# Weighted one-hot selectors of the first scatter-add loop built one turn ahead, between the window accumulations

A Trainium2 kernel in raw Bass, reviewed for correctness before it was run.

## The reference

~~~python
import numpy as np
import jax
import jax.numpy as jnp
def _softmax(x, axis=-1):
    return jax.nn.softmax(x, axis=axis)
def _gelu(x):
    return jax.nn.gelu(x, approximate=True)
def _silu(x):
    return jax.nn.silu(x)
def _sigmoid(x):
    return jax.nn.sigmoid(x)
def _layernorm(x, axis=-1, eps=1e-05):
    m = jnp.mean(x, axis=axis, keepdims=True)
    v = jnp.var(x, axis=axis, keepdims=True)
    return (x - m) / jnp.sqrt(v + eps)
def _scatter_add(tgt, idx, src, axis=0):
    return tgt.at[idx].add(src)
def _segment_sum(src, seg, n):
    return jax.ops.segment_sum(src, seg, n)
kernel_name = 'mk_gnn_ffn_d1_gnn_r8_4cca5f'
def setup_inputs(seed: int=0):
    np.random.seed(seed)
    _w = jnp.asarray
    def _rec_inputs():
        import jax
        import jax.numpy as jnp
        _gk = jax.random.key(seed)
        x = -0.0002117 + 1 * jax.random.normal(jax.random.fold_in(_gk, 1), (6250, 256), jnp.float32)
        src = jax.random.randint(jax.random.fold_in(_gk, 2), (100000,), 0, 6250, jnp.int32)
        dst = jax.random.randint(jax.random.fold_in(_gk, 3), (100000,), 0, 6250, jnp.int32)
        _o = jnp.argsort(dst, stable=True)
        src = src[_o]
        dst = dst[_o]
        edge_weight = jax.random.uniform(jax.random.fold_in(_gk, 12), (100000,), jnp.float32, 0.0, 1)
        return (x, src, dst, edge_weight)
    x, src, dst, edge_weight = _rec_inputs()
    def _L0_gnn_setup():
        import jax, jax.numpy as jnp
        import numpy as np
        BN_EPS = 1e-05
        IDX = np.array([[0, 1, 2, 3, 4, 5, 6, 7], [1, 0, 3, 2, 5, 4, 7, 6], [2, 3, 0, 1, 6, 7, 4, 5], [3, 2, 1, 0, 7, 6, 5, 4], [4, 5, 6, 7, 0, 1, 2, 3], [5, 4, 7, 6, 1, 0, 3, 2], [6, 7, 4, 5, 2, 3, 0, 1], [7, 6, 5, 4, 3, 2, 1, 0]], dtype=np.int32)
        SIGN = np.array([[1, 1, 1, 1, 1, 1, 1, 1], [1, -1, 1, -1, 1, -1, -1, 1], [1, -1, -1, 1, 1, 1, -1, -1], [1, 1, -1, -1, 1, -1, 1, -1], [1, -1, -1, -1, -1, 1, 1, 1], [1, 1, -1, 1, -1, -1, -1, 1], [1, 1, 1, -1, -1, 1, -1, -1], [1, -1, 1, 1, -1, -1, 1, -1]], dtype=np.float32)
        def make_octonion_mul(kernel):
            in8, out = kernel.shape
            out8 = out // 8
            a = kernel.reshape(in8, 8, out8).transpose(1, 0, 2)
            blocks = jnp.asarray(SIGN)[:, :, None, None] * a[jnp.asarray(IDX)]
            return jnp.transpose(blocks, (1, 2, 0, 3)).reshape(8 * in8, out)
        key = jax.random.key(seed)
        ks = jax.random.split(key, 5)
        N, E, D_IN, D_OUT = (12500, 400000, 256, 256)
        stdv = float(np.sqrt(6.0 / (D_IN // 8 + D_OUT)))
        return {'x': jax.random.normal(ks[0], (N, D_IN), dtype=jnp.float32), 'weight': jax.random.uniform(ks[1], (D_IN // 8, D_OUT), dtype=jnp.float32, minval=-stdv, maxval=stdv), 'gamma': jnp.ones((D_OUT,), dtype=jnp.float32), 'beta': jnp.zeros((D_OUT,), dtype=jnp.float32), 'edge_weight': jax.random.uniform(ks[2], (E,), dtype=jnp.float32), 'edge_src': jax.random.randint(ks[3], (E,), 0, N, dtype=jnp.int32), 'edge_dst': jax.random.randint(ks[4], (E,), 0, N, dtype=jnp.int32)}
    _L0_gnn_all = _L0_gnn_setup()
    _L0_gnn_in = {k: v for k, v in _L0_gnn_all.items() if k in ('weight', 'gamma', 'beta')}
    del _L0_gnn_all
    def _L0_ffn_setup():
        import jax, jax.numpy as jnp
        import numpy as np
        B, N, D = (16, 512, 256)
        NUM_EXPERTS, TOP_K, HEADS = (4, 2, 4)
        N_EDGES = 131072
        LN_EPS = 1e-05
        def _layernorm(x, g, b):
            mu = x.mean(-1, keepdims=True)
            var = ((x - mu) ** 2).mean(-1, keepdims=True)
            return (x - mu) * jax.lax.rsqrt(var + LN_EPS) * g + b
        def _forward(x, edge_index, W_gat, att_src, att_dst, b_gat, ln_gamma, ln_beta, W1, b1, W2, b2):
            Bc, Nc, Dc = x.shape
            M = Bc * Nc
            x_flat = x.reshape(M, Dc)
            h = (x_flat @ W_gat).reshape(M, HEADS, NUM_EXPERTS)
            loops = jnp.arange(M, dtype=edge_index.dtype)
            src = jnp.concatenate([edge_index[0], loops])
            dst = jnp.concatenate([edge_index[1], loops])
            a_src = (h * att_src).sum(-1)
            a_dst = (h * att_dst).sum(-1)
            e = jax.nn.leaky_relu(a_src[src] + a_dst[dst], negative_slope=0.2)
            e_max = jax.ops.segment_max(e, dst, num_segments=M)
            ee = jnp.exp(e - e_max[dst])
            denom = jax.ops.segment_sum(ee, dst, num_segments=M)
            alpha = ee / (denom[dst] + 1e-16)
            msg = h[src] * alpha[:, :, None]
            agg = jax.ops.segment_sum(msg, dst, num_segments=M).reshape(M, HEADS * NUM_EXPERTS) + b_gat
            scores = _layernorm(agg, ln_gamma, ln_beta).reshape(M, HEADS, NUM_EXPERTS).mean(1)
            scores = scores.reshape(Bc, Nc, NUM_EXPERTS)
            topk_s, topk_i = jax.lax.top_k(scores, TOP_K)
            w = jax.nn.softmax(topk_s, axis=-1)
            out = jnp.zeros_like(x)
            for ei in range(NUM_EXPERTS):
                g = jnp.where(topk_i == ei, w, 0.0).sum(-1)
                hh = jax.nn.gelu(x @ W1[ei] + b1[ei], approximate=False)
                out = out + g[..., None] * (hh @ W2[ei] + b2[ei])
            return out
        key = jax.random.key(seed)
        ks = jax.random.split(key, 8)
        s = 0.05
        return {'x': jax.random.normal(ks[0], (B, N, D), jnp.float32), 'W_gat': jax.random.normal(ks[1], (D, HEADS * NUM_EXPERTS), jnp.float32) * s, 'att_src': jax.random.normal(ks[2], (HEADS, NUM_EXPERTS), jnp.float32) * s, 'att_dst': jax.random.normal(ks[3], (HEADS, NUM_EXPERTS), jnp.float32) * s, 'b_gat': jnp.zeros((HEADS * NUM_EXPERTS,), jnp.float32), 'ln_gamma': jnp.ones((HEADS * NUM_EXPERTS,), jnp.float32), 'ln_beta': jnp.zeros((HEADS * NUM_EXPERTS,), jnp.float32), 'W1': jax.random.normal(ks[4], (NUM_EXPERTS, D, 2 * D), jnp.float32) * s, 'b1': jnp.zeros((NUM_EXPERTS, 2 * D), jnp.float32), 'W2': jax.random.normal(ks[5], (NUM_EXPERTS, 2 * D, D), jnp.float32) * s, 'b2': jnp.zeros((NUM_EXPERTS, D), jnp.float32), 'edge_index': jax.random.randint(ks[6], (2, N_EDGES), 0, B * N, jnp.int32)}
    _L0_ffn_all = _L0_ffn_setup()
    _L0_ffn_in = {k: v for k, v in _L0_ffn_all.items() if k in ('W_gat', 'att_src', 'att_dst', 'b_gat', 'ln_gamma', 'ln_beta', 'W1', 'b1', 'W2', 'b2', 'edge_index')}
    del _L0_ffn_all
    return {'x': x, 'src': src, 'dst': dst, 'edge_weight': edge_weight, 'L0_gnn_weight': _L0_gnn_in['weight'], 'L0_gnn_gamma': _L0_gnn_in['gamma'], 'L0_gnn_beta': _L0_gnn_in['beta'], 'L0_ffn_W_gat': _L0_ffn_in['W_gat'], 'L0_ffn_att_src': _L0_ffn_in['att_src'], 'L0_ffn_att_dst': _L0_ffn_in['att_dst'], 'L0_ffn_b_gat': _L0_ffn_in['b_gat'], 'L0_ffn_ln_gamma': _L0_ffn_in['ln_gamma'], 'L0_ffn_ln_beta': _L0_ffn_in['ln_beta'], 'L0_ffn_W1': _L0_ffn_in['W1'], 'L0_ffn_b1': _L0_ffn_in['b1'], 'L0_ffn_W2': _L0_ffn_in['W2'], 'L0_ffn_b2': _L0_ffn_in['b2'], 'L0_ffn_edge_index': _L0_ffn_in['edge_index']}
def reference(x, src, dst, edge_weight, L0_gnn_weight, L0_gnn_gamma, L0_gnn_beta, L0_ffn_W_gat, L0_ffn_att_src, L0_ffn_att_dst, L0_ffn_b_gat, L0_ffn_ln_gamma, L0_ffn_ln_beta, L0_ffn_W1, L0_ffn_b1, L0_ffn_W2, L0_ffn_b2, L0_ffn_edge_index):
    import jax
    import jax.numpy as jnp
    def _L0_gnn_ref(x, weight, gamma, beta, edge_weight, edge_src, edge_dst):
        import jax, jax.numpy as jnp
        import numpy as np
        BN_EPS = 1e-05
        IDX = np.array([[0, 1, 2, 3, 4, 5, 6, 7], [1, 0, 3, 2, 5, 4, 7, 6], [2, 3, 0, 1, 6, 7, 4, 5], [3, 2, 1, 0, 7, 6, 5, 4], [4, 5, 6, 7, 0, 1, 2, 3], [5, 4, 7, 6, 1, 0, 3, 2], [6, 7, 4, 5, 2, 3, 0, 1], [7, 6, 5, 4, 3, 2, 1, 0]], dtype=np.int32)
        SIGN = np.array([[1, 1, 1, 1, 1, 1, 1, 1], [1, -1, 1, -1, 1, -1, -1, 1], [1, -1, -1, 1, 1, 1, -1, -1], [1, 1, -1, -1, 1, -1, 1, -1], [1, -1, -1, -1, -1, 1, 1, 1], [1, 1, -1, 1, -1, -1, -1, 1], [1, 1, 1, -1, -1, 1, -1, -1], [1, -1, 1, 1, -1, -1, 1, -1]], dtype=np.float32)
        def make_octonion_mul(kernel):
            in8, out = kernel.shape
            out8 = out // 8
            a = kernel.reshape(in8, 8, out8).transpose(1, 0, 2)
            blocks = jnp.asarray(SIGN)[:, :, None, None] * a[jnp.asarray(IDX)]
            return jnp.transpose(blocks, (1, 2, 0, 3)).reshape(8 * in8, out)
        N = x.shape[0]
        hamilton = make_octonion_mul(weight)
        support = x @ hamilton
        msgs = edge_weight[:, None] * support[edge_src]
        out = jax.ops.segment_sum(msgs, edge_dst, num_segments=N)
        mean = jnp.mean(out, axis=0)
        var = jnp.var(out, axis=0)
        out = (out - mean) * jax.lax.rsqrt(var + BN_EPS) * gamma + beta
        return jnp.tanh(out)
    def _L0_ffn_ref(x, W_gat, att_src, att_dst, b_gat, ln_gamma, ln_beta, W1, b1, W2, b2, edge_index):
        import jax, jax.numpy as jnp
        import numpy as np
        B, N, D = (16, 512, 256)
        NUM_EXPERTS, TOP_K, HEADS = (4, 2, 4)
        N_EDGES = 131072
        LN_EPS = 1e-05
        def _layernorm(x, g, b):
            mu = x.mean(-1, keepdims=True)
            var = ((x - mu) ** 2).mean(-1, keepdims=True)
            return (x - mu) * jax.lax.rsqrt(var + LN_EPS) * g + b
        def _forward(x, edge_index, W_gat, att_src, att_dst, b_gat, ln_gamma, ln_beta, W1, b1, W2, b2):
            Bc, Nc, Dc = x.shape
            M = Bc * Nc
            x_flat = x.reshape(M, Dc)
            h = (x_flat @ W_gat).reshape(M, HEADS, NUM_EXPERTS)
            loops = jnp.arange(M, dtype=edge_index.dtype)
            src = jnp.concatenate([edge_index[0], loops])
            dst = jnp.concatenate([edge_index[1], loops])
            a_src = (h * att_src).sum(-1)
            a_dst = (h * att_dst).sum(-1)
            e = jax.nn.leaky_relu(a_src[src] + a_dst[dst], negative_slope=0.2)
            e_max = jax.ops.segment_max(e, dst, num_segments=M)
            ee = jnp.exp(e - e_max[dst])
            denom = jax.ops.segment_sum(ee, dst, num_segments=M)
            alpha = ee / (denom[dst] + 1e-16)
            msg = h[src] * alpha[:, :, None]
            agg = jax.ops.segment_sum(msg, dst, num_segments=M).reshape(M, HEADS * NUM_EXPERTS) + b_gat
            scores = _layernorm(agg, ln_gamma, ln_beta).reshape(M, HEADS, NUM_EXPERTS).mean(1)
            scores = scores.reshape(Bc, Nc, NUM_EXPERTS)
            topk_s, topk_i = jax.lax.top_k(scores, TOP_K)
            w = jax.nn.softmax(topk_s, axis=-1)
            out = jnp.zeros_like(x)
            for ei in range(NUM_EXPERTS):
                g = jnp.where(topk_i == ei, w, 0.0).sum(-1)
                hh = jax.nn.gelu(x @ W1[ei] + b1[ei], approximate=False)
                out = out + g[..., None] * (hh @ W2[ei] + b2[ei])
            return out
        return _forward(x, edge_index, W_gat, att_src, att_dst, b_gat, ln_gamma, ln_beta, W1, b1, W2, b2)
    x = x + _L0_gnn_ref(_layernorm(x, axis=-1), L0_gnn_weight, L0_gnn_gamma, L0_gnn_beta, edge_weight, src, dst)
    x = x + _L0_ffn_ref(_layernorm(x, axis=-1)[None], L0_ffn_W_gat, L0_ffn_att_src, L0_ffn_att_dst, L0_ffn_b_gat, L0_ffn_ln_gamma, L0_ffn_ln_beta, L0_ffn_W1, L0_ffn_b1, L0_ffn_W2, L0_ffn_b2, L0_ffn_edge_index)[0]
    return x
_drawn_inputs = setup_inputs
def setup_inputs(seed=0):
    import zlib
    import numpy as np
    out = dict(_drawn_inputs(seed))
    spreads = {'L0_gnn_gamma': (1.0, 0.2),
     'L0_gnn_beta': (0.0, 0.1),
     'L0_ffn_b_gat': (0.0, 0.1),
     'L0_ffn_ln_gamma': (1.0, 0.2),
     'L0_ffn_ln_beta': (0.0, 0.1),
     'L0_ffn_b1': (0.0, 0.1),
     'L0_ffn_b2': (0.0, 0.1)}
    factors = {}
    for name, (base, spread) in spreads.items():
        noise = np.random.default_rng([zlib.crc32(name.encode()), seed]).standard_normal(out[name].shape)
        drawn = base * np.exp(spread * noise) if base else spread * noise
        out[name] = jnp.asarray(drawn.astype(out[name].dtype))
    for name, factor in factors.items():
        out[name] = (out[name] * factor).astype(out[name].dtype)
    return out
~~~

## The kernel before

This version passed the check below.

Parts that the change does not touch are left out, as marked.

~~~python
import concourse.bass as bass
import concourse.mybir as mybir
from contextlib import ExitStack, contextmanager
P = 128
IDX = [[0, 1, 2, 3, 4, 5, 6, 7], [1, 0, 3, 2, 5, 4, 7, 6], [2, 3, 0, 1, 6, 7, 4, 5], [3, 2, 1, 0, 7, 6, 5, 4],
       [4, 5, 6, 7, 0, 1, 2, 3], [5, 4, 7, 6, 1, 0, 3, 2], [6, 7, 4, 5, 2, 3, 0, 1], [7, 6, 5, 4, 3, 2, 1, 0]]
SIGN = [[1, 1, 1, 1, 1, 1, 1, 1], [1, -1, 1, -1, 1, -1, -1, 1], [1, -1, -1, 1, 1, 1, -1, -1],
        [1, 1, -1, -1, 1, -1, 1, -1], [1, -1, -1, -1, -1, 1, 1, 1], [1, 1, -1, 1, -1, -1, -1, 1],
        [1, 1, 1, -1, -1, 1, -1, -1], [1, -1, 1, 1, -1, -1, 1, -1]]
BIG = 1e30
EPS = 1e-5
class Chain:
    def __init__(self, eng, sem):
        self.eng, self.sem, self.base, self.n, self.turn = eng, sem, 0, 0, None
    def value(self):
        return self.base + self.n if self.turn is None else self.turn + (self.base + self.n)
    def __call__(self, ins):
        self.mark(ins)
        self.wait()
    def mark(self, ins):
        ins.then_inc(self.sem, 1)
        self.n += 1
# ... lines 23 to 32 left out
def gnn_moe(nc, x, src, dst, edge_weight, gnn_w, gnn_gamma, gnn_beta, w_gat, att_src, att_dst, b_gat,
            ln_gamma, ln_beta, w1, b1, w2, b2, edge_index, out):
    f32, bf16, i32, u32 = mybir.dt.float32, mybir.dt.bfloat16, mybir.dt.int32, mybir.dt.uint32
    ALU, ACT, AX = mybir.AluOpType, mybir.ActivationFunctionType, mybir.AxisListType
    N, D = x.shape
    NT = -(-N // P)
    NP = NT * P
    LAST = N - (NT - 1) * P
    E1 = src.shape[0]
    FULL = E1 // P
    REST = E1 - FULL * P
    ROWB = -(-(FULL + 1 + NT + 1) // P)
    STEPS = FULL + 1 + NT
    HS = 13
    TURNS = 32
    assert TURNS * 2 * HS >= STEPS and (TURNS + 1) * 2 * HS <= ROWB * P
    E2 = edge_index.shape[1]
    RUN = E2 // P
    GT = 4
    HT = 16
    RT = RUN // (2 * HT)
    assert RT == TURNS and RUN % (2 * HT) == 0
    CH = 2 * HT
    NE, FF = w1.shape[0], w1.shape[2]
    H = w_gat.shape[1] // NE
    HE = H * NE
    KD = D // P
    MF = FF // P
    TB = 2 * P
    FT = NP // TB
    assert FT * TB + P == NP and FT < TURNS and FT % 2 == 0
    LOADS = 7
    LN = NT // LOADS
    CT = 3
    LAG = 3
    N0 = CT + 2
    N1 = N0 + (NT - 1) // 2
    W = HE + 2 * H
    LF = H + HE
    SINK = E2
    def dram(name, shape, dt=f32):
        return nc.dram_tensor(name, shape, dt).ap()
# ... lines 75 to 85 left out
    with ctx:
        def sb(name, shape, dt=f32):
            return ctx.enter_context(nc.sbuf_tensor(name, shape, dt))
        def sem(name):
            return ctx.enter_context(nc.semaphore(name))
# ... lines 91 to 95 left out
        x3T = acc
        regC = sb("regC", [P, 2 * HS * (D + P)])
        rows = regC[:, 0:2 * HS * D].rearrange("p (a s d) -> p a s d", a=2, s=HS)
        onehot = regC[:, 2 * HS * D:2 * HS * (D + P)].rearrange("p (a s d) -> p a s d", a=2, s=HS)
        w1s = regC[:, 0:NE * KD * FF].rearrange("p (e k f) -> p e k f", e=NE, k=KD)
        w2s = regC[:, NE * KD * FF:NE * KD * FF + NE * MF * D].rearrange("p (e k f) -> p e k f", e=NE, k=MF)
# ... lines 102 to 104 left out
        EX = NE * (KD * FF + MF * D)
        EXB = EX + NE * D
        oltb = regC[:, EXB:EXB + GT * P].bitcast(bf16).rearrange("p (a b c) -> p a b c", a=2, b=GT)
        assert EXB + GT * P <= 2 * HS * (D + P)
        b2s = regC[0:1, EX:EX + NE * D].rearrange("p (e d) -> p e d", e=NE)
        RD = 3 * ROWB * P
# ... lines 111 to 123 left out
        regE = sb("regE", [P, 4 * ROWB * P + 16])
        stcol = regE[:, 0:RD].rearrange("p (q k) -> p q k", q=3)
        step_src = regE[:, RD:RD + ROWB * P].bitcast(u32)
        xin = regE[:, 0:2 * D].rearrange("p (a d) -> p a d", a=2)
# ... lines 128 to 155 left out
        iot = sb("iot", [P, P], i32)
        iof = sb("iof", [P, P])
        iob = sb("iob", [P, P], bf16)
        pidx = sb("pidx", [P, ROWB], i32)
# ... lines 160 to 165 left out
        ZC = 148
        ZR = (E2 + NP) * H // P // ZC
# ... lines 168 to 177 left out
        CB = -(-NP // 512)
# ... lines 179 to 188 left out
        jki = sb("jki", [P, ROWB], i32)
        wins = sb("wins", [1, 2 * TURNS, 16], i32)
        idxr = sb("idxr", [P, 2, 16], u32)
        cnt = sb("cnt", [P, NT])
# ... lines 193 to 241 left out
        YB = NT * D // ((NE + 1) * D)
        YR = YB + 2 * HS * (D + P) // ((NE + 1) * D)
        def ring(b):
            reg, k = (regB, b) if b < YB else (regC, b - YB)
            return reg[:, k * (NE + 1) * D:(k + 1) * (NE + 1) * D].rearrange("p (e d) -> p e d", e=NE + 1)
        bank = [ctx.enter_context(nc.psum_tensor(f"bank{i}", [P, 512], f32)) for i in range(8)]
        def slot(s):
            return bank[s % 7][:, 0:D]
        SB = HS - 7
        s_fill = sem("s_fill")
# ... lines 252 to 260 left out
        s_v = sem("s_v")
        s_idx, s_oh, s_hist, s_sel, s_step, s_acc = [sem(n) for n in ("s_idx", "s_oh", "s_hist", "s_sel", "s_step", "s_acc")]
        s_row = [sem("s_row0"), sem("s_row1")]
        s_zero, s_adz = sem("s_zero"), sem("s_adz")
# ... lines 265 to 289 left out
        s_out = [sem(f"s_out{i}") for i in range(YR)]
        def each(ap, n):
            return ap.unsqueeze(2).to_broadcast([ap.shape[0], ap.shape[1], n])
        def every(ap, n):
            return ap.unsqueeze(1).to_broadcast([ap.shape[0], n, ap.shape[1]])
        block = ctx.enter_context(nc.Block())
        @block.sync
        def _(sp):
            sp.sem_inc(s_hist, 2)
            sp.sem_inc(s_hh, MF)
            sp.sem_inc(s_yo, 2)
            sp.sem_inc(s_acc, SB)
            sp.sem_inc(s_g, 3)
            sp.sem_inc(s_t, 1)
            sp.sem_inc(s_u, 1)
            sp.sem_inc(s_gm, 1)
            sp.sem_inc(s_px, 2)
            sp.sem_inc(s_x3, 1)
            sp.sem_inc(s_bc, 1)
            for s in s_x2d + s_lcd + s_yd:
                sp.sem_inc(s, 16)
            sp.wait_ge(s_fill, 1)
            with nc.allow_non_contiguous_dma(reason="short parameter vectors"):
                for q, a in ((0, src), (1, dst)):
                    fb = (ROWB - 1) * P
                    sp.dma_start(eint[:, 0:ROWB - 1, q, :], a[0:fb * P].rearrange("(c p e) -> p c e", p=P, e=P)).then_inc(s_edge, 16)
                    sp.dma_start(eint[0:FULL - fb, ROWB - 1, q, :], a[fb * P:FULL * P].rearrange("(p e) -> p e", e=P)).then_inc(s_edge, 16)
                    sp.dma_start(eint[FULL - fb:FULL - fb + 1, ROWB - 1, q, 0:REST], a[FULL * P:E1].rearrange("(a e) -> a e", a=1)).then_inc(s_edge, 16)
                sp.dma_start(erow[:, 0:ROWB - 1, 2, :], edge_weight[0:fb * P].rearrange("(c p e) -> p c e", p=P, e=P)).then_inc(s_edge, 16)
                sp.dma_start(erow[0:FULL - fb, ROWB - 1, 2, :], edge_weight[fb * P:FULL * P].rearrange("(p e) -> p e", e=P)).then_inc(s_edge, 16)
                sp.dma_start(erow[FULL - fb:FULL - fb + 1, ROWB - 1, 2, 0:REST], edge_weight[FULL * P:E1].rearrange("(a e) -> a e", a=1)).then_inc(s_edge, 16)
                for c in range(LOADS):
                    n0, n1 = c * LN, min((c + 1) * LN, NT - 1)
                    sp.dma_start(xa[:, n0:n1, :], x[n0 * P:n1 * P, :].rearrange("(n p) d -> p n d", p=P)).then_inc(s_x[c], 16)
                sp.dma_start(xa[0:LAST, NT - 1, :], x[(NT - 1) * P:N, :]).then_inc(s_x[LOADS - 1], 16)
                sp.dma_start(kint[:, :], edge_index[1, :].rearrange("(p t) -> p t", p=P)).then_inc(s_gat, 16)
                sp.dma_start(sint[:, :], edge_index[0, :].rearrange("(p t) -> p t", p=P)).then_inc(s_gat, 16)
                for g in range(4):
                    sp.dma_start(ham4[32 * g:32 * g + 32, :], gnn_w[:, :]).then_inc(s_par, 16)
                sp.dma_start(gam[:, :], gnn_gamma.rearrange("(m p) -> p m", p=P)).then_inc(s_par, 16)
                sp.dma_start(bet[:, :], gnn_beta.rearrange("(m p) -> p m", p=P)).then_inc(s_par, 16)
                sp.dma_start(wg[:, :, 0:HE], w_gat.rearrange("(k p) f -> p k f", p=P)).then_inc(s_par, 16)
                for q, a in ((0, att_src), (1, att_dst)):
                    sp.dma_start(attb[:, q, :], a.rearrange("h e -> (h e)").partition_broadcast(P)).then_inc(s_par, 16)
                for q, a in ((0, b_gat), (1, ln_gamma), (2, ln_beta)):
                    sp.dma_start(gatp[:, q, :], a.partition_broadcast(P)).then_inc(s_par, 16)
                for e in range(NE):
                    sp.dma_start(b1s[:, e, :], b1[e, :].rearrange("(m p) -> p m", p=P)).then_inc(s_par, 16)
            sp.wait_ge(s_rows, 1)
            sp.dma_start(rows_d.rearrange("(c p) w -> p c w", p=P), erow[:, :, :, :].rearrange("p c q e -> p c (q e)")).then_inc(s_rowsd, 16)
            for c in range(LOADS):
                sp.wait_ge(s_x1, c + 1)
                sp.dma_start(x1_d[c * LN * P:(c + 1) * LN * P, :].rearrange("(n p) d -> p n d", p=P),
                             xa[:, c * LN:(c + 1) * LN, :]).then_inc(s_x1d, 16)
            sp.wait_ge(s_win, 1)
            with nc.allow_non_contiguous_dma(reason="896 window numbers"):
                sp.dma_start(win_d.rearrange("(c p) -> p c", p=P), jki[:, :]).then_inc(s_wind, 16)
            sp.wait_ge(s_wind, 16)
            sp.dma_start(wins[:, :, 0:HS], win_d[0:2 * TURNS * HS].rearrange("(o a s) -> o a s", o=1, s=HS)).then_inc(s_wind, 16)
            sp.wait_ge(s_zero, 2)
            sp.dma_start(adst_d.rearrange("(p q t) h -> p q (t h)", p=P, q=ZR), every(zero[:, :], ZR)).then_inc(s_adz, 16)
            sp.dma_start(sorted_d.rearrange("(p q t) w -> p q (t w)", p=P, q=HT), every(zero[:, 0:P], HT)).then_inc(s_adz, 16)
            sp.dma_start(sums_d[SINK:SINK + 1, :], sinkrow[:, :]).then_inc(s_adz, 16)
            sp.wait_ge(s_step, 2 * HS * TURNS)
            for e in range(NE):
                sp.dma_start(w1s[:, e, :, :], w1[e].rearrange("(k p) f -> p k f", p=P)).then_inc(s_wexp, 16)
                sp.dma_start(w2s[:, e, :, :], w2[e].rearrange("(k p) f -> p k f", p=P)).then_inc(s_wexp, 16)
            sp.dma_start(b2s, b2.rearrange("(a e) d -> a e d", a=1)).then_inc(s_wexp, 16)
            def load_x(n, hf, rows_n=P):
                sp.wait_ge(s_px, n + 1)
                sp.dma_start(xin[0:rows_n, hf, :], x[bass.ds(n * P, rows_n), :]).then_inc(s_xin[hf], 16)
            def store_x2(n, hf):
                sp.wait_ge(s_x2, n + 1)
                sp.dma_start(x2_d[bass.ds(n * P, P), :], x2o[:, hf, :]).then_inc(s_x2d[hf], 16)
            with sp.Fori(0, (NT - 1) // 2) as i:
                load_x(i * 2, 0)
                load_x(i * 2 + 1, 1)
                store_x2(i * 2, 0)
                store_x2(i * 2 + 1, 1)
            load_x(NT - 1, 0, LAST)
            store_x2(NT - 1, 0)
            sp.wait_ge(s_tab, NT)
            sp.dma_start(node_d.rearrange("(n p) w -> p n w", p=P), tab[:, :, :]).then_inc(s_noded, 16)
            for hf in range(2):
                sp.wait_ge(s_scat[hf], 16 * HT * RT)
            sp.dma_start(pay[:, 0:RUN, :], sorted_d.rearrange("(p t) w -> p t w", p=P)).then_inc(s_srt, 16)
            with nc.allow_non_contiguous_dma(reason="one key of each partition"):
                sp.wait_ge(s_lastk, 1)
                sp.dma_start(lastkey_d, lastk[:, :]).then_inc(s_lastd, 16)
                sp.wait_ge(s_lastd, 16)
                sp.dma_start(keyp[1:P, :], lastkey_d[0:P - 1, :]).then_inc(s_lastd, 16)
            sp.wait_ge(s_ads, 16 * NT)
            sp.dma_start(adraw, adst_d[0:E2, :].rearrange("(p t) h -> p t h", p=P)).then_inc(s_adr, 16)
            def store_sums(t, hf):
                sp.wait_ge(s_lc, t + 1)
                sp.dma_start(sums_d[0:E2, :].rearrange("(p t) w -> p t w", p=P)[:, bass.ds(t * CH, CH), :],
                             lc[:, hf, :, :]).then_inc(s_lcd[hf], 16)
            def store_y(t):
                for a in range(2):
                    sp.wait_ge(s_yo, t * (2 * NE) + (2 * NE + 1 + a))
                    sp.dma_start(y_d[bass.ds(t * TB + a * P, P), :, :], yo[:, a, :, :]).then_inc(s_yd[a], 16)
            AHEAD = LAG + 1
            for t in range(AHEAD):
                store_y(t)
                if t >= LAG:
                    store_sums(t - LAG, (t - LAG) % 2)
            with sp.Fori(AHEAD // 2, FT // 2) as i:
                for hf in range(2):
                    store_y(i * 2 + hf)
                    store_sums(i * 2 + (hf - LAG), (hf - LAG) % 2)
            sp.wait_ge(s_yo, (2 * FT + 1) * NE + 2)
            sp.dma_start(y_d[FT * TB:FT * TB + P, :, :], yo[:, 0, :, :]).then_inc(s_yd[0], 16)
            for t in range(FT - LAG, TURNS):
                store_sums(t, t % 2)
            sp.wait_ge(s_yd[0], 16 * (FT + 2))
            sp.wait_ge(s_yd[1], 16 * (FT + 1))
            sp.wait_ge(s_x2d[0], 16 * (NT // 2 + 2))
            sp.wait_ge(s_x2d[1], 16 * (NT // 2 + 1))
            def store_out(k):
                m = P if k < NT - 1 else LAST
                sp.wait_ge(s_cmb, k + 1)
                sp.dma_start(out[k * P:k * P + m, :], ring(k % YR)[0:m, NE, :]).then_inc(s_out[k % YR], 16)
            LEAD = 4
            stored = 0
            for n in range(NT):
                b, m = n % YR, (P if n < NT - 1 else LAST)
                if n >= YR:
                    while stored < n - YR + LEAD:
                        store_out(stored)
# ... lines 419 to 427 left out
        def _(pool):
# ... lines 429 to 444 left out
            pool.wait_ge(s_x1d, 16 * LOADS)
            with pool.Fori(0, TURNS) as i:
                for hf in range(2):
                    pool.wait_ge(s_idx, i * 2 + (hf + 1))
                    pool.sem_inc(s_begun, 1)
                    for s in range(HS):
                        pool.indirect_dma_start(rows[:, hf, s, :], None, x1_d,
                                                bass.IndirectOffsetOnAxis(ap=idxr[:, hf, s:s + 1], axis=0)
# ... lines 453 to 485 left out
            for s in s_lcd:
                pool.wait_ge(s, 16 * (TURNS // 2 + 1))
            pool.indirect_dma_start(frow[:, :], None, sums_d, bass.IndirectOffsetOnAxis(ap=fidx[:, :], axis=0)).then_inc(s_frow, 16)
            pool.wait_ge(s_fst, 1)
# ... lines 490 to 495 left out
        def _(act):
# ... lines 497 to 518 left out
            def next_tanh(n):
                act.activation(tt[:, :, :], gnn[:, :, bass.ds(n * P, P)], ACT.Copy).then_inc(s_tt, 1)
            def node(n, hf, gi, turn, ahead=True):
                if gi == 0 and not (isinstance(n, int) and n == 0):
                    act.wait_ge(s_tabp, n)
                    act.activation(tab[:, bass.ds(n - 1, 1), :].rearrange("p a w -> p (a w)"), bank[7][:, 0:W], ACT.Copy).then_inc(s_tab, 1)
                if gi == 1:
                    act.wait_ge(s_mvn, n + 1)
# ... lines 527 to 531 left out
                if gi == 3:
                    act.wait_ge(s_x3t, n + 1)
                    act.activation(xt[:, :, :], bank[6][:, 0:D].rearrange("p (k n) -> p k n", k=KD), ACT.Copy)
                    act.activation(x3T[:, :, bass.ds(n * P, P)], bank[6][:, 0:D].rearrange("p (k n) -> p k n", k=KD),
                                   ACT.Copy).then_inc(s_x3c, 1)
            def gnn_block(b, w=512):
                act.wait_ge(s_bo, b + 1)
                for m in range(KD):
                    ins = act.activation(gnn[:, m, bass.ds(b * 512, w)], bank[5 + m][:, 0:w], ACT.Copy)
                ins.then_inc(s_bc, 1)
            def turn(i, extra):
# ... lines 543 to 564 left out
            NG = HT // GT
# ... lines 566 to 588 left out
            def experts(i, halves=2):
                T = halves * P
# ... lines 591 to 612 left out
            outputs(FT, NE - 1, 1)
            with act.Fori(FT - LAG, TURNS) as i:
                exponentials(i)
            act.wait_ge(s_ce, 1)
# ... lines 617 to 628 left out
        def _(dve):
# ... lines 630 to 644 left out
            dve.wait_ge(s_cst, 2)
            dve.tensor_copy(iof[:, :], iot[:, :])
            dve.tensor_copy(iob[:, :], iot[:, :])
            dve.tensor_copy(pidf[:, :], pidx[:, :])
# ... lines 649 to 657 left out
            ins.then_inc(s_bef, 1)
            def stats(c):
                dve.wait_ge(s_x[c], 16 if c < LOADS - 1 else 32)
                for n in range(c * LN, (c + 1) * LN):
                    ins = dve.bn_stats(st1[:, n, :], xa[:, n, :])
                v(ins)
                for n in range(c * LN, (c + 1) * LN):
                    ins = dve.bn_aggr(mv1[:, n, :], st1[:, n, :])
                ins.then_inc(s_mv1, 1)
            def norms(c):
                part = slice(c * LN, (c + 1) * LN)
                dve.wait_ge(s_sd1, c + 1)
                v(dve.reciprocal(rs1[:, part], sd1[:, part]))
                dve.scalar_tensor_tensor(nb1[:, part], mv1[:, part, 0], -1.0, rs1[:, part], ALU.mult, ALU.mult).then_inc(s_rs1, 1)
            WALK = 3
            for c in range(WALK):
                stats(c)
                if c:
                    norms(c - 1)
            dve.wait_ge(s_ik, 1)
            v(dve.tensor_copy(ikf[:, :], bank[0][:, 0:ROWB]))
            dve.tensor_copy(iku[:, :], ikf[:, :]).then_inc(s_iku, 1)
            v(dve.tensor_tensor(jkf[:, :], pidf[:, :], ikf[:, :], ALU.subtract))
            v(dve.tensor_scalar(jkf[:, :], jkf[:, :], float(NT - 1), float(P), ALU.min, ALU.mult))
            dve.tensor_copy(jki[:, :], jkf[:, :]).then_inc(s_win, 1)
            for c in range(WALK, LOADS):
                stats(c)
                norms(c - 1)
            norms(LOADS - 1)
            dve.wait_ge(s_strow, 16 * ROWB)
            for c in range(ROWB):
                ins = dve.tensor_scalar(strow[:, c, 1, :], strow[:, c, 1, :], jkf[:, c:c + 1], None, ALU.subtract)
            ins.then_inc(s_dl, 1)
            for q in range(3):
                dve.wait_ge(s_tr, q + 1)
                v.mark(dve.tensor_copy(stcol[:, q, 0:4 * P], bank[1 + 2 * q][:, :]))
                v.mark(dve.tensor_copy(stcol[:, q, 4 * P:ROWB * P], bank[2 + 2 * q][:, 0:(ROWB - 4) * P]))
            v.wait()
            v(dve.tensor_copy(step_src, stcol[:, 0, :]))
            dve.wait_ge(s_gat, 32)
            v.mark(dve.tensor_scalar(pay[:, 0:RUN, 1], sint[:, :], float(N - 1), 0.0, ALU.min, ALU.max))
            v(dve.tensor_scalar(pay[:, 0:RUN, 0], kint[:, :], 0.0, 2.0**33, ALU.is_lt, ALU.mult))
            v(dve.tensor_tensor(pay[:, 0:RUN, 0], pay[:, 0:RUN, 0], kint[:, :], ALU.add))
            v(dve.tensor_scalar(pay[:, 0:RUN, 0], pay[:, 0:RUN, 0], float(N), None, ALU.min))
            v(dve.tensor_copy(kint[:, :], pay[:, 0:RUN, 0]))
            v(dve.tensor_single_scalar(sint[:, :], kint[:, :], P - 1, ALU.bitwise_and))
            v(dve.tensor_copy(lo[:, 0:RUN], sint[:, :]))
            v(dve.tensor_single_scalar(sint[:, :], kint[:, :], 7, ALU.arith_shift_right))
            v(dve.tensor_copy(hi[:, 0:RUN], sint[:, :]))
            dve.wait_ge(s_par, 16 * 16)
            dve.memset(grow[:, :, :, :].rearrange("p a b c -> p (a b c)")[:, KD * D:], 0.0)
            S8 = D // 8
            for q in range(8):
                r = slice(32 * (q % 4), 32 * (q % 4) + 32)
                for p in range(8):
                    j = IDX[p][q]
                    dve.tensor_scalar(ham[r, q // 4, p * S8:(p + 1) * S8], ham4[r, j * S8:(j + 1) * S8],
                                      float(SIGN[p][q]), None, ALU.mult)
            for k in range(KD):
                for q in range(2):
                    v(dve.tensor_tensor(wt[:, :], wg[:, k, 0:HE], attb[:, q, :], ALU.mult))
                    v(dve.tensor_reduce(wg[:, k, HE + q * H:HE + (q + 1) * H], wt[:, :].rearrange("p (h e) -> p h e", h=H),
                                        AX.X, ALU.add))
            v(dve.memset(regB[:, :], 0.0))
            for hf in range(2):
                dve.tensor_copy(idxr[:, hf, 0:HS], step_src[:, hf * HS:(hf + 1) * HS]).then_inc(s_idx, 1)
            regs = [dve.alloc_register(f"win{s}") for s in range(HS)]
            dve.wait_ge(s_wind, 32)
            with dve.Fori(0, TURNS) as i:
                for hf in range(2):
                    dve.wait_ge(s_hist, i * 2 + (hf + 1))
                    at = i * CH + hf * HT
                    dve.tensor_tensor(ol[:, hf, :, :], every(iob[:, :], HT), each(lo[:, bass.ds(at, HT)], P), ALU.is_equal)
                    dve.tensor_tensor(oh[:, hf, :, :], every(iob[:, 0:NT], HT), each(hi[:, bass.ds(at, HT)], NT),
                                      ALU.is_equal).then_inc(s_oh, 1)
                    for s in range(HS):
                        k = i * (2 * HS) + (hf * HS + s)
                        ins = dve.tensor_scalar(onehot[:, hf, s, :], iof[:, :], stcol[:, 1, bass.ds(k, 1)],
                                                stcol[:, 2, bass.ds(k, 1)], ALU.is_equal, ALU.mult)
                    ins.then_inc(s_sel, 1)
                for hf in range(2):
                    dve.load(regs, wins[0:1, bass.ds(i * 2 + hf, 1), 0:HS])
                    for s in range(HS):
                        k = i * (2 * HS) + (hf * HS + s)
                        w = dve.snap(regs[s], min_val=0, max_val=(NT - 1) * P)
                        dve.wait_ge(s_step, k + 1)
                        dve.wait_ge(s_acc, k + SB)
                        dve.tensor_tensor(acc[:, :, bass.ds(w, P)], acc[:, :, bass.ds(w, P)],
                                          slot(s).rearrange("p (k n) -> p k n", k=KD), ALU.add).then_inc(s_acc, 1)
                    dve.tensor_copy(idxr[:, hf, 0:HS], step_src[:, bass.ds((i + 1) * (2 * HS) + hf * HS, HS)]).then_inc(s_idx, 1)
            dve.wait_ge(s_hist, 2 * TURNS + 2)
            v(dve.tensor_copy(cnt[:, :], bank[7][:, 0:NT]))
            dve.tensor_tensor(vcol[:, :], cnt[:, NT - 1:NT], above[:, LAST:LAST + 1], ALU.mult).then_inc(s_cnt, 1)
            dve.memset(totx[:, 0:1], 0.0)
            dve.wait_ge(s_pre, 1)
            v.mark(dve.tensor_copy(cnt[:, NT - 1:NT], vcol[:, :]))
            v.mark(dve.tensor_copy(runp[:, 1:2], bank[6][:, 128:129]))
            v(dve.tensor_copy(tots[:, :], bank[6][:, 64:64 + NT]))
            v(dve.tensor_tensor_scan(totx[:, 1:NT + 1], ones[:, 0:NT], tots[:, :], 0.0, ALU.mult, ALU.add))
            v(dve.tensor_tensor(basef[:, :], bank[6][:, 0:NT], totx[:, 0:NT], ALU.add))
            dve.tensor_copy(run4[:, GT - 1, GT - 1, :], basef[:, :]).then_inc(s_t0, 1)
            v(dve.tensor_tensor(runp[:, 1:2], runp[:, 1:2], totx[:, NT - 1:NT], ALU.add))
            v(dve.tensor_scalar(runp[:, 1:2], runp[:, 1:2], float(P - 1), 1.0 / P, ALU.add, ALU.mult))
            v(dve.tensor_scalar(runi[:, :], runp[:, 1:2], 0.5 / P - 0.5, 1.0, ALU.add, ALU.max))
            v(dve.tensor_copy(runp[:, 0:1], runi[:, :]))
            v.mark(dve.tensor_scalar(runp[:, 3:4], runp[:, 0:1], -1.0, float(RUN), ALU.mult, ALU.add))
            v(dve.reciprocal(runp[:, 1:2], runp[:, 0:1]))
            v(dve.tensor_scalar(runp[:, 2:3], runp[:, 1:2], 0.5, -0.5, ALU.mult, ALU.add))
            def partition_of(out, pos):
                return dve.tensor_scalar(out, pos, runp[:, 1:2], runp[:, 2:3], ALU.mult, ALU.add)
            def place(out, pos, part):
                return dve.scalar_tensor_tensor(out, part, runp[:, 3:4], pos, ALU.mult, ALU.add)
            def onehots(G, hf, gi):
                g0 = gi * GT
                dve.tensor_tensor(ol[:, hf, g0:g0 + GT, :], every(iob[:, :], GT), each(lo[:, bass.ds(G * GT, GT)], P), ALU.is_equal)
                dve.tensor_tensor(oh[:, hf, g0:g0 + GT, :], every(iob[:, 0:NT], GT), each(hi[:, bass.ds(G * GT, GT)], NT),
                                  ALU.is_equal).then_inc(s_ol, 1)
            for g in range(HT // GT - 1):
                onehots(g, 0, g)
            def gnn_stats(b, w=512):
                dve.wait_ge(s_bc, b + 2)
                for m in range(KD):
                    ins = dve.bn_stats(stb[:, m, bass.ds(b, 1), :].rearrange("p a s -> p (a s)"), gnn[:, m, bass.ds(b * 512, w)])
                ins.then_inc(s_bn, 1)
            NG = HT // GT
            def products(G, hf, gi):
                g0 = gi * GT
                dve.wait_ge(s_g, G + 3)
                dve.tensor_tensor(gm[:, :, :], bank[4][:, 0:GT * NT].rearrange("p (a b) -> p a b", a=GT),
                                  oh[:, hf, g0:g0 + GT, :], ALU.mult).then_inc(s_gm, 1)
            def sums(G, i, hf, gi, meanwhile=None):
                g0 = gi * GT
                dve.wait_ge(s_gm, G + 1)
                v.mark(dve.tensor_reduce(posf[:, :], gm[:, :, :], AX.X, ALU.add))
                if gi == 0 and not (isinstance(i, int) and i == 0):
                    dve.wait_ge(s_scat[hf], i * (16 * HT))
                dve.tensor_copy(payr[:, hf, g0:g0 + GT, :], pay[:, bass.ds(i * CH + (hf * HT + g0), GT), :])
                if meanwhile:
                    meanwhile()
                v.wait()
                v(partition_of(posq[:, :], posf[:, :]))
                place(posr[:, hf, g0:g0 + GT], posf[:, :], posq[:, :]).then_inc(s_pos, 1)
            def rank(i, hf, gi):
                G = i * (2 * NG) + (hf * NG + gi)
                ph, pg = hf if gi else 1 - hf, (gi - 1) % NG
                first = isinstance(i, int) and G == 0
                if not first:
                    products(G, ph, pg)
                dve.wait_ge(s_eq, G + 1)
                dve.tensor_tensor(ub[:, :, :], bank[2][:, :].rearrange("p (a b) -> p a b", a=GT), every(above[:, :], GT),
                                  ALU.mult).then_inc(s_u, 1)
                def ahead():
                    onehots(G + (NG - 1), hf if gi == 0 else 1 - hf, (gi - 1) % NG)
                if first:
# ... lines 812 to 846 left out
            RG = 2 * 2 * NG
# ... lines 848 to 855 left out
            turn(N1, "last")
            v(dve.tensor_scalar(t49[:, 0, :], cnt[:, :], 0.0, None, ALU.is_equal))
            v(partition_of(q49[:, :], basef[:, :]))
            v(place(t49[:, 1, :], basef[:, :], q49[:, :]))
            v(dve.tensor_scalar(t49[:, 2, :], iof[:, 0:NT], float(P), pidf[:, 0:1], ALU.mult, ALU.add))
            v(dve.scalar_tensor_tensor(t49[:, 2, :], t49[:, 2, :], float(E2), t49[:, 1, :], ALU.add, ALU.subtract))
            v(dve.tensor_tensor(t49[:, 2, :], t49[:, 2, :], t49[:, 0, :], ALU.mult))
# ... lines 863 to 884 left out
            dve.wait_ge(s_lastd, 32)
            v.mark(dve.tensor_tensor(keep[:, 1:RUN], pay[:, 1:RUN, 0], pay[:, 0:RUN - 1, 0], ALU.is_equal))
            v(dve.tensor_tensor(keep[:, 0:1], key0[:, :], keyp[:, :], ALU.is_equal))
            v.mark(dve.tensor_scalar(neg[:, :], keep[:, :], -1.0, BIG, ALU.add, ALU.mult))
            v(dve.tensor_scalar(same[:, :], pay[:, 0:RUN, 0], key0[:, :], None, ALU.is_equal))
            v(dve.tensor_reduce(nfirst[:, :], same[:, :], AX.X, ALU.add))
            v(dve.tensor_tensor(nfirst[:, :], nfirst[:, :], runp[:, 0:1], ALU.min))
# ... lines 892 to 903 left out
            def chunk(i, j):
# ... lines 905 to 914 left out
                for hf in range(2):
                    dve.tensor_copy(gidx[:, hf, :], pay[:, bass.ds((t + 1) * CH + hf * HT, HT), 1]).then_inc(s_gidx, 1)
                tc = bass.ds(t * CH, CH)
                v(dve.tensor_tensor(sc[:, :, :], hc[:, HE:HE + H, :], adst[:, :, tc], ALU.add))
                v(dve.scalar_tensor_tensor(sc[:, :, :], sc[:, :, :], 0.2, sc[:, :, :], ALU.mult, ALU.max))
# ... lines 920 to 952 left out
            per = 2 * (2 + 1 + 1 + 1 + H + 1 + 1 + 1 + 1 + H + HE + 1 + 1)
            with v.loop(0, TURNS // 2, per) as i:
                chunk_or_none(i, 0)
                chunk_or_none(i, 1)
            v.mark(dve.tensor_copy(cin[:, 0, 0:H], last[:, 0:H]))
            v.mark(dve.tensor_copy(cin[:, 0, H:LF].rearrange("p (h e) -> p h e", h=H), each(last[:, 0:H], NE)))
            v.mark(dve.tensor_copy(cin[:, 1, :], last[:, H:W]))
            v(dve.tensor_scalar(cf[:, 2:3], nfirst[:, :], runp[:, 0:1], None, ALU.is_equal))
            v(dve.tensor_tensor(cf[:, 2:3], cf[:, 2:3], keep[:, 0:1], ALU.mult))
            v(dve.tensor_scalar(cf[:, 2:3], cf[:, 2:3], -1.0, BIG, ALU.add, ALU.mult))
# ... lines 963 to 991 left out
            def h3(ap):
                return ap.rearrange("p (n h) -> p n h", h=H)
            def he(ap):
                return ap.rearrange("p (n f) -> p n f", f=HE)
            def bc(ap):
                return each(ap, NE)
            v(dve.tensor_tensor(h3(f4[0]), tab[:, :, HE:HE + H], tab[:, :, HE + H:W], ALU.add))
            v(dve.scalar_tensor_tensor(f4[0], f4[0], 0.2, f4[0], ALU.mult, ALU.max))
# ... lines 1000 to 1011 left out
            def g3(ap):
                return ap.rearrange("p (g e) -> p g e", e=NE)
            v.mark(dve.tensor_tensor(g3(fin[0]), g3(fin[0]), bc(f4[2]), ALU.mult))
            v(dve.tensor_tensor(g3(fin[1]), g3(fin[1]), bc(f4[3]), ALU.mult))
# ... lines 1016 to 1066 left out
        def _(pe):
# ... lines 1068 to 1080 left out
            pe.matmul(bank[7][:, 0:NT], zero[:, 0:P], zero[:, 0:NT], start=True, stop=False, skip_group_check=True)
            with pe.Fori(0, TURNS) as i:
                for hf in range(2):
                    pe.wait_ge(s_oh, i * 2 + (hf + 1))
                    for t in range(HT):
                        ins = pe.matmul(bank[7][:, 0:NT], ol[:, hf, t, :], oh[:, hf, t, :], start=False, stop=False, skip_group_check=True)
                    ins.then_inc(s_hist, 1)
                    pe.wait_ge(s_row[hf], (i + 1) * (16 * HS))
                    pe.wait_ge(s_sel, i * 2 + (hf + 1))
                    for s in range(HS):
                        pe.wait_ge(s_acc, i * (2 * HS) + (hf * HS + s + 1))
                        for m in range(KD):
                            ins = pe.matmul(slot(s)[:, m * P:(m + 1) * P], rows[:, hf, s, m * P:(m + 1) * P],
                                            onehot[:, hf, s, :], start=True, stop=True)
                        ins.then_inc(s_step, 1)
            pe.wait_ge(s_cnt, 1)
            pe.wait_ge(s_acc, 2 * HS * TURNS + SB)
            pe.matmul(bank[6][:, 0:NT], above[:, :], cnt[:, :], start=True, stop=True)
            pe.matmul(bank[6][:, 64:64 + NT], ones[:, :], cnt[:, :], start=True, stop=True)
            pe.matmul(bank[6][:, 128:129], ones[:, :], vcol[:, :], start=True, stop=True).then_inc(s_pre, 1)
            def gnn_block(b, w=512):
                pe.wait_ge(s_bc, b + 1)
                for m in range(KD):
                    for k in range(KD):
                        ins = pe.matmul(bank[5 + m][:, 0:w], ham[:, k, m * P:(m + 1) * P], acc[:, k, bass.ds(b * 512, w)],
                                        start=k == 0, stop=k == KD - 1)
                ins.then_inc(s_bo, 1)
            NG = HT // GT
# ... lines 1109 to 1112 left out
            def rank(i, hf, gi):
                G = i * (2 * NG) + (hf * NG + gi)
# ... lines 1115 to 1198 left out
            def up(i, e, m, T):
                pe.wait_ge(s_hh, i * (NE * MF) + (e * MF + m + 1))
                for k in range(KD):
                    ins = pe.matmul(bank[m][:, 0:T], w1s[:, e, k, m * P:(m + 1) * P], x3T[:, k, bass.ds(i * TB, T)],
                                    start=k == 0, stop=k == KD - 1)
                ins.then_inc(s_up, 1)
# ... lines 1205 to 1212 left out
            def experts(i, halves=2):
                T = halves * P
# ... lines 1215 to 1235 left out
_INS = ["x", "src", "dst", "edge_weight", "L0_gnn_weight", "L0_gnn_gamma", "L0_gnn_beta", "L0_ffn_W_gat",
        "L0_ffn_att_src", "L0_ffn_att_dst", "L0_ffn_b_gat", "L0_ffn_ln_gamma", "L0_ffn_ln_beta", "L0_ffn_W1",
        "L0_ffn_b1", "L0_ffn_W2", "L0_ffn_b2", "L0_ffn_edge_index"]
def kernel(**inputs):
# ... lines 1240 to 1245 left out
    for name in _INS:
        a = _np.ascontiguousarray(inputs[name])
        arrays[f"in_{name}_dram"] = a
        args.append(nc.dram_tensor(f"in_{name}_dram", a.shape, _mybir.dt.from_np(a.dtype), kind="ExternalInput").ap())
    shape = inputs["x"].shape
    args.append(nc.dram_tensor("out_0_dram", shape, _mybir.dt.float32, kind="ExternalOutput").ap())
    gnn_moe(nc, *args)
    r = _run(nc, [arrays], core_ids=[0])
    return r.results[0]["out_0_dram"]
~~~

## The change

The graph aggregation multiplies gathered rows by weighted one-hot matrices on TensorE, and VectorE adds each product into a window of `acc`. The change builds the selectors of turn 0 before the loop. Inside the loop it rebuilds each selector slot for the next turn as soon as the step that used it has been accumulated, so TensorE finds its selectors ready at the start of a turn. The two half-turn loops on VectorE become one, and the sync engine also waits for the last selector before it reuses the shared regions.

~~~diff
--- before.py
+++ after.py
@@ -350,8 +350,9 @@
             sp.dma_start(adst_d.rearrange("(p q t) h -> p q (t h)", p=P, q=ZR), every(zero[:, :], ZR)).then_inc(s_adz, 16)
             sp.dma_start(sorted_d.rearrange("(p q t) w -> p q (t w)", p=P, q=HT), every(zero[:, 0:P], HT)).then_inc(s_adz, 16)
             sp.dma_start(sums_d[SINK:SINK + 1, :], sinkrow[:, :]).then_inc(s_adz, 16)
             sp.wait_ge(s_step, 2 * HS * TURNS)
+            sp.wait_ge(s_sel, 2 * TURNS + 2)
             for e in range(NE):
                 sp.dma_start(w1s[:, e, :, :], w1[e].rearrange("(k p) f -> p k f", p=P)).then_inc(s_wexp, 16)
                 sp.dma_start(w2s[:, e, :, :], w2[e].rearrange("(k p) f -> p k f", p=P)).then_inc(s_wexp, 16)
             sp.dma_start(b2s, b2.rearrange("(a e) d -> a e d", a=1)).then_inc(s_wexp, 16)
@@ -718,10 +719,17 @@
                     v(dve.tensor_tensor(wt[:, :], wg[:, k, 0:HE], attb[:, q, :], ALU.mult))
                     v(dve.tensor_reduce(wg[:, k, HE + q * H:HE + (q + 1) * H], wt[:, :].rearrange("p (h e) -> p h e", h=H),
                                         AX.X, ALU.add))
             v(dve.memset(regB[:, :], 0.0))
+            def weighted(k, hf, s):
+                return dve.tensor_scalar(onehot[:, hf, s, :], iof[:, :], stcol[:, 1, bass.ds(k, 1)],
+                                         stcol[:, 2, bass.ds(k, 1)], ALU.is_equal, ALU.mult)
             for hf in range(2):
                 dve.tensor_copy(idxr[:, hf, 0:HS], step_src[:, hf * HS:(hf + 1) * HS]).then_inc(s_idx, 1)
+            for hf in range(2):
+                for s in range(HS):
+                    ins = weighted(hf * HS + s, hf, s)
+                ins.then_inc(s_sel, 1)
             regs = [dve.alloc_register(f"win{s}") for s in range(HS)]
             dve.wait_ge(s_wind, 32)
             with dve.Fori(0, TURNS) as i:
                 for hf in range(2):
@@ -729,22 +737,18 @@
                     at = i * CH + hf * HT
                     dve.tensor_tensor(ol[:, hf, :, :], every(iob[:, :], HT), each(lo[:, bass.ds(at, HT)], P), ALU.is_equal)
                     dve.tensor_tensor(oh[:, hf, :, :], every(iob[:, 0:NT], HT), each(hi[:, bass.ds(at, HT)], NT),
                                       ALU.is_equal).then_inc(s_oh, 1)
-                    for s in range(HS):
-                        k = i * (2 * HS) + (hf * HS + s)
-                        ins = dve.tensor_scalar(onehot[:, hf, s, :], iof[:, :], stcol[:, 1, bass.ds(k, 1)],
-                                                stcol[:, 2, bass.ds(k, 1)], ALU.is_equal, ALU.mult)
-                    ins.then_inc(s_sel, 1)
-                for hf in range(2):
                     dve.load(regs, wins[0:1, bass.ds(i * 2 + hf, 1), 0:HS])
                     for s in range(HS):
                         k = i * (2 * HS) + (hf * HS + s)
                         w = dve.snap(regs[s], min_val=0, max_val=(NT - 1) * P)
                         dve.wait_ge(s_step, k + 1)
                         dve.wait_ge(s_acc, k + SB)
                         dve.tensor_tensor(acc[:, :, bass.ds(w, P)], acc[:, :, bass.ds(w, P)],
                                           slot(s).rearrange("p (k n) -> p k n", k=KD), ALU.add).then_inc(s_acc, 1)
+                        ins = weighted(k + 2 * HS, hf, s)
+                    ins.then_inc(s_sel, 1)
                     dve.tensor_copy(idxr[:, hf, 0:HS], step_src[:, bass.ds((i + 1) * (2 * HS) + hf * HS, HS)]).then_inc(s_idx, 1)
             dve.wait_ge(s_hist, 2 * TURNS + 2)
             v(dve.tensor_copy(cnt[:, :], bank[7][:, 0:NT]))
             dve.tensor_tensor(vcol[:, :], cnt[:, NT - 1:NT], above[:, LAST:LAST + 1], ALU.mult).then_inc(s_cnt, 1)
~~~

## The check

The check is the build for the chip, then a run in the instruction-level simulator with its race detector on. The run must end, and the outputs must be finite and agree with the reference within bounds. The ways it can end:

A. it passes
B. a data race: two accesses to the same memory (SBUF, PSUM or DRAM) that nothing orders, a PSUM bank conflict among them
C. a semaphore race: a wait that different increments can meet, or an increment or clear that is not ordered with a wait and can change what the wait sees
D. deadlock or hang: instructions wait on each other for ever, whether the build finds the cycle, the simulator stops, or the run times out
E. NaN or inf turns up in an output or on the way
F. wrong values: finite, but they differ from the reference by more than the check allows
G. a read of memory that was never written or still holds another tile's data, or an access out of bounds
H. the build refuses the kernel: no space, an operand or instruction that the hardware rules do not allow, or a check of the builder such as low-precision accumulation
I. the chip stops the program with an error

## The review, before the run

Sizes: `NT` = 49, `FULL` = 781, `ROWB` = 7, `STEPS` = 831, `HS` = 13, `TURNS` = 32, so the loop runs 832 steps.

**onehot, RAW.** VectorE writes it and TensorE reads it after `pe.wait_ge(s_sel, i * 2 + (hf + 1))`. The prologue raises `s_sel` to 1 and 2, each on the last of 13 ordered writes. Trip (i, hf) raises it to 2(i+1)+hf+1, exactly what TensorE asks for at trip i+1. Slots and `k` agree: `weighted(k + 2 * HS, hf, s)` fills the slot of the same hf and s one turn later.

**onehot, WAR and WAW.** The rewrite follows `dve.wait_ge(s_step, k + 1)`. TensorE raises `s_step` on the second of the two matmuls that read `onehot[:, hf, s, :]`. That matmul ran only after the `s_sel` value covering the previous write, so both hazards are closed through TensorE. This includes prologue against trip 0.

**Bounds and written bytes.** The last index is 31·26+25+26 = 857, below 896, and `(TURNS + 1) * 2 * HS <= ROWB * P` asserts it. `stcol` is copied over all 896 columns for each q, so the surplus turn reads written data. Its 26 selectors are never multiplied.

**Prologue operands.** `stcol` is closed by `v.wait()`, and `iof` by the many chain waits after it. The prologue no longer follows `dve.wait_ge(s_wind, 32)`, but that wait protects `wins`, which is still read after it. Earlier edge staging is drained by the `s_strow` and `s_tr` waits.

**Deadlock.** VectorE now posts `s_oh` for hf 1 only after accumulating hf 0. TensorE needs that value only after its 13 steps of hf 0, so the orders match. In those steps `s_acc >= k+1` with the initial `SB` = 6 asks for accumulations up to k−6, which VectorE supplies while waiting only on `s_step` and on `s_acc` for its own earlier accumulations. `s_hist` starts at 2, and (i, hf) needs 2i+hf+1, which TensorE's previous block of that half provides.

**PSUM slots.** These are unchanged. The nearest earlier user of a bank is k−6 across a half boundary or k−7 inside a half, and both are covered by `s_acc`. Histogram work stays in `bank[7]`.

**acc.** `dve.wait_ge(s_acc, k + SB)` still demands every earlier accumulation, so the interleaved selector writes change nothing. The addition order is unchanged, and so are the values.

**idxr and rows.** The copy into `idxr` still follows all 13 `s_step` waits of its half. Those imply `s_row`, so the gathers have finished reading `idxr`.

**Handover of regC and regE.** This deserves the least trust. Formerly `s_step` = 832 implied the last read of `stcol` and the last write of `onehot`. Now 26 selector builds form a surplus turn, and the last can run after that count. `w1s`, `w2s` and `b2s` overlap `onehot`, and `xin` overlaps the start of `stcol`.

The new `sp.wait_ge(s_sel, 2 * TURNS + 2)` asks for 66. The increments total 2 + 64 = 66, so the wait is reachable and covers the last write. The weight loads and `load_x` both come after it in the sync queue.

`oltb` covers regC columns 9216 to 9728, which are selector slots 20 to 23. In the code shown, the rank work starts with VectorE's `onehots`, after the chained `v(...)` waits. TensorE's later work also waits for `s_cnt`, posted after the loop. What remains is an unseen waiter on `s_step` alone in the omitted Pool or ScalarE lines that writes either region.

**Build.** Integer and register `k` both go through `bass.ds`, as elsewhere in the kernel. Up to twelve window registers are now live while selector offsets are computed, which adds slight register pressure.

A 88%, B 5%, C 1%, D 1%, E 0.5%, F 1%, G 1%, H 2%, I 0.5%.

Forecast: A

## The result

The version passed the check.

## An earlier try

An earlier version of this change failed with a data race:

~~~text
RaceCondition: Single-core race (core 0)
WRITE(regC) without proper synchronization with prior op WRITE(regC) which is DVE instruction #2114, but this WRITE is only synchronized with DVE instructions through #2113. The current op is SDMA packets on HWDGE queue of SP (qSPDynamicHW) engines 0 (#56 on engine 0).
Prior Instruction I-3324 : DVE TensorScalarPtr out=[dt.float32@regC_set+9088:[[9984, 128], [1, 128]]] in=[dt.float32@iof_set:[[128, 128], [1, 128]], dt.float32@regE_set:R[DVE_tmp_3329][[3600, 128], [1, 1]], dt.float32@regE_set:R[DVE_tmp_3335][[3600, 128], [1, 1]]] op0=AluOpType.is_equal reverse0=False op1=AluOpType.mult reverse1=False apply_transpose=False is_tensor_scalar_addr=False is_scalar_tensor_tensor=False is_tensor_tensor_scan=False negate_second_output=False 
Current Instruction I-138 :  SP DMACopy out=[dt.float32@regC_set+8192:[[9984, 1], [1, 1024]]] in=[dt.float32@in_L0_ffn_b2_dram_set:[[1024, 1], [1, 1024]]] queue=qSPDynamicHW mode=Copy oob_is_err=True cce_op=AluOpType.bypass single_packet=False ant_dge_precooked=True  update:S[s_wexp]+=16
~~~

From that version to this one:

~~~diff
--- before.py
+++ after.py
@@ -345,18 +345,19 @@
             with nc.allow_non_contiguous_dma(reason="896 window numbers"):
                 sp.dma_start(win_d.rearrange("(c p) -> p c", p=P), jki[:, :]).then_inc(s_wind, 16)
             sp.wait_ge(s_wind, 16)
             sp.dma_start(wins[:, :, 0:HS], win_d[0:2 * TURNS * HS].rearrange("(o a s) -> o a s", o=1, s=HS)).then_inc(s_wind, 16)
             sp.wait_ge(s_zero, 2)
             sp.dma_start(adst_d.rearrange("(p q t) h -> p q (t h)", p=P, q=ZR), every(zero[:, :], ZR)).then_inc(s_adz, 16)
             sp.dma_start(sorted_d.rearrange("(p q t) w -> p q (t w)", p=P, q=HT), every(zero[:, 0:P], HT)).then_inc(s_adz, 16)
             sp.dma_start(sums_d[SINK:SINK + 1, :], sinkrow[:, :]).then_inc(s_adz, 16)
             sp.wait_ge(s_step, 2 * HS * TURNS)
+            sp.wait_ge(s_sel, 2 * TURNS + 2)
             for e in range(NE):
                 sp.dma_start(w1s[:, e, :, :], w1[e].rearrange("(k p) f -> p k f", p=P)).then_inc(s_wexp, 16)
                 sp.dma_start(w2s[:, e, :, :], w2[e].rearrange("(k p) f -> p k f", p=P)).then_inc(s_wexp, 16)
             sp.dma_start(b2s, b2.rearrange("(a e) d -> a e d", a=1)).then_inc(s_wexp, 16)
             def load_x(n, hf, rows_n=P):
                 sp.wait_ge(s_px, n + 1)
                 sp.dma_start(xin[0:rows_n, hf, :], x[bass.ds(n * P, rows_n), :]).then_inc(s_xin[hf], 16)
             def store_x2(n, hf):
                 sp.wait_ge(s_x2, n + 1)
~~~

## Which parts matter

Each of these was run through the same check:

- the change without its part at lines 354 to 354 (from `for e in range(NE):`) of the kernel before: failed with a data race ("RaceCondition: Single-core race (core 0) / WRITE(regC) without proper synchronization with prior op WRITE(regC) which is DVE instruction #2114, but this WRITE is only synchronized with DVE instructions through #2113. The current op is SDMA packets on HWDGE queue of SP (qSPDynamicHW) engines 0 (#56 on engine 0). / Prior Instruction I-3324 : DVE TensorScalarPtr out=[dt.float32@regC_set+9088:[[9984, 128], [1, 128]]] in=[dt.float32@iof_set:[[128, 128], [1, 128]], dt.float32@regE_set:R[DVE_tmp_3329][[3600, 128], [1, 1]], dt.float32@regE_set:R[DVE_tmp_3335][[3")
- the change without its part at lines 733 to 738 (from `for s in range(HS):`) of the kernel before: failed with a data race ("RaceCondition: Single-core race (core 0) / WRITE(regC) without proper synchronization with prior op WRITE(regC) which is DVE instruction #246, but this WRITE is only synchronized with DVE instructions through #243. / Prior Instruction I-2761 : DVE TensorScalarPtr out=[dt.float32@regC_set+6656:[[9984, 128], [1, 128]]] in=[dt.float32@iof_set:[[128, 128], [1, 128]], dt.float32@regE_set+896:[[3600, 128], [1, 1]], dt.float32@regE_set+1792:[[3600, 128], [1, 1]]] op0=AluOpType.is_equal reverse0=False op1=AluOpType.mult reverse1=False apply_transpose=False is_te")

## Why

**Handover of `regC`.** This is the place that the earlier try and the first run with a part left out decide. `w2s` spans columns 4096 to 8192, `b2s` 8192 to 9216, and `onehot` starts at 6656 with 128 columns per selector. So `w2s` lies over selectors 0 to 11 and `b2s` over selectors 12 to 19.

The loop now ends by building 26 selectors for a turn that never runs. Before the change, `sp.wait_ge(s_step, 2 * HS * TURNS)` was enough: each selector was written before the matmul that counted.

Now it stops short, and the amount can be counted. The last step is k = 831. TensorE enters it on `pe.wait_ge(s_acc, i * (2 * HS) + (hf * HS + s + 1))`, which is 832. `s_acc` starts at `SB` = 6, so 826 accumulations are implied, ending with k = 825 = 31·26 + 19.

The accumulation of selector slot 19 is thus covered, and the `weighted` call directly behind it is not. Slots 19 to 25 remain open. Only slot 19 lies under a weight load.

The earlier try lacked the wait on `s_sel` and failed there. The prior write is at `regC_set+9088`, which is 6656 + 19·128. The current one is the `b2` load at `regC_set+8192`, "only synchronized with DVE instructions through #2113", one short of #2114. Leaving that part out of the change gave the same error.

`sp.wait_ge(s_sel, 2 * TURNS + 2)` asks for 66. Two increments before the loop and 64 in it make 66, so the wait can be met only after the last build. A threshold of 64 or 65 would still leave slot 19 open, and 67 would never be met (neither was run).

**Rewriting a selector.** `weighted(k + 2 * HS, hf, s)` follows `dve.wait_ge(s_step, k + 1)`. TensorE raises `s_step` on the last matmul that reads that slot, after waiting for the `s_sel` count of the previous write. One path therefore orders both the read and the older write before the new write.

The second run with a part left out shows that the path is needed. It kept the old in-loop builds beside the new ones. The prior write, VectorE #246, is at `regC_set+6656` with fixed inputs `regE_set+896` and `regE_set+1792`. That is slot 0 built before the loop.

The synchronized point is #243. Two `idxr` copies stand between the chained `memset` of `regB` and that build, so #243 fits the `memset`. `s_wind` and the pre-credited `s_hist` order nothing against the early builds. The printed message is cut off before the current instruction; by the code it is the old build of slot 0.

**Turn alignment.** TensorE in turn i asks for `s_sel` of 2i + hf + 1. The early builds supply 1 and 2, and turn i − 1 supplies the rest. Building for `k` instead of `k + 2 * HS` would weight rows with the wrong edges (not run).

**Progress.** `s_oh` of the second half is now posted after the first half's accumulations. TensorE needs it only after its steps of the first half, and those accumulations wait only on `s_step` and `s_acc`.

**Reads past the real steps.** The last index is 857, inside the 896 columns copied into `stcol`.

The evidence does not show which waits in the omitted lines protect the other views of `regC` and `regE`; the pass covers them only as a whole.

## On a chip

The pass says nothing about whether the turn is faster. The Trainium skill's SBUF page says a VectorE `tensor_scalar` in a 2-port mode holds the port pair shared with GpSimd and delays GpSimd's descriptor writing, so the moved selector builds may meet the Pool engine's gathers at other moments; no timing is shown.

## The review in hindsight

The forecast was right. The deciding step was "Now 26 selector builds form a surplus turn, and the last can run after that count", followed by the count of 66; the earlier try failed at that handover, on a surplus build though not the last one.

Two details were loose. "`w1s`, `w2s` and `b2s` overlap `onehot`" is wrong for `w1s`, which ends at column 4096 while `onehot` starts at 6656. The `xin` concern also does not touch the selectors: `xin` spans columns 0 to 512 of `regE`, inside `stcol` row q = 0, while `weighted` reads q = 1 and 2 from column 896 on.

The review also stopped short of counting how far `s_step` reaches. With `s_acc` starting at 6, it covers the surplus builds through slot 18 and leaves 19 to 25, so `b2s` is the only weight load that the old wait fails.

## What to carry to other kernels

When work for the next turn is pulled into a loop and the last turn is not cut off, that turn produces a surplus that no consumer waits for. For every later reuse of that buffer, check what orders it after the surplus writes as well as after the consumer's reads; the consumer's count alone may stop short of the writes. Count how far the old wait reaches through the credits: here it fell short by seven builds, and one of them lay under a weight load. Rewriting a buffer that VectorE itself wrote also needs an ordered path, as the run that kept both sets of builds showed.
